# A change to a kernel

A Trainium2 kernel in raw Bass. Each change is traced through the code before it is run; then its result is given, and at the end why.

## The inputs

From the reference program:

~~~python
kernel_name = 'mk_pixart_seq_d4_seqx_r4_d05e4d'
~~~

The reference program's inputs, by name, type and shape:

~~~text
x: float32 [2, 1024, 256]
ctx_1024: float32 [2, 64, 256]
cond_1024: float32 [2, 256]
L0_xcond_Wq: float32 [256, 256]
L0_xcond_bq: float32 [256]
L0_xcond_Wkv: float32 [256, 512]
L0_xcond_bkv: float32 [512]
L0_xcond_Wp: float32 [256, 256]
L0_xcond_bp: float32 [256]
L0_xcond_Wss_q: float32 [256, 512]
L0_xcond_bss_q: float32 [512]
L0_xcond_Wss_kv: float32 [256, 512]
L0_xcond_bss_kv: float32 [512]
L1_xcond_ln_gamma: float32 [256]
L1_xcond_ln_beta: float32 [256]
L1_xcond_Wq: float32 [256, 256]
L1_xcond_Wk: float32 [256, 256]
L1_xcond_Wv: float32 [256, 256]
L1_xcond_router_W: float32 [768, 3]
L1_xcond_router_b: float32 [3]
L1_xcond_e_w1: float32 [3, 768, 512]
L1_xcond_e_b1: float32 [3, 512]
L1_xcond_e_w2: float32 [3, 512, 256]
L1_xcond_e_b2: float32 [3, 256]
L1_xcond_gate_w1: float32 [768, 256]
L1_xcond_gate_b1: float32 [256]
L1_xcond_gate_w2: float32 [256, 256]
L1_xcond_gate_b2: float32 [256]
L1_xcond_out_w: float32 [256, 256]
L1_xcond_out_b: float32 [256]
L2_xcond_W_mod: float32 [256, 1536]
L2_xcond_b_mod: float32 [1536]
L2_xcond_W_qkv: float32 [256, 768]
L2_xcond_b_qkv: float32 [768]
L2_xcond_W_proj: float32 [256, 256]
L2_xcond_b_proj: float32 [256]
L2_xcond_W_qc: float32 [256, 256]
L2_xcond_b_qc: float32 [256]
L2_xcond_W_kvc: float32 [256, 512]
L2_xcond_b_kvc: float32 [512]
L2_xcond_W_cproj: float32 [256, 256]
L2_xcond_b_cproj: float32 [256]
L2_xcond_W_mlp1: float32 [256, 1024]
L2_xcond_b_mlp1: float32 [1024]
L2_xcond_W_mlp2: float32 [1024, 256]
L2_xcond_b_mlp2: float32 [256]
L3_xcond_w_ada: float32 [256, 2304]
L3_xcond_b_ada: float32 [2304]
L3_xcond_w_qkv: float32 [256, 768]
L3_xcond_b_qkv: float32 [768]
L3_xcond_w_so: float32 [256, 256]
L3_xcond_b_so: float32 [256]
L3_xcond_w_q: float32 [256, 256]
L3_xcond_b_q: float32 [256]
L3_xcond_w_kv: float32 [256, 512]
L3_xcond_b_kv: float32 [512]
L3_xcond_w_co: float32 [256, 256]
L3_xcond_b_co: float32 [256]
L3_xcond_w_m1: float32 [256, 2048]
L3_xcond_b_m1: float32 [2048]
L3_xcond_w_m2: float32 [1024, 256]
L3_xcond_b_m2: float32 [256]
~~~

## The kernel

This version passes the check below. Parts that the changes do not touch are left out, as marked.

~~~python
from contextlib import ExitStack
import numpy as np
import concourse.bass as bass
import concourse.mybir as mybir
F32 = mybir.dt.float32
F32R = mybir.dt.float32r
ALU = mybir.AluOpType
ACT = mybir.ActivationFunctionType
X = mybir.AxisListType.X
P = 128
D = 256
KC = D // P
B = 2
L = 1024
T = L // P
NB = 2
TB = T // NB
BLK = TB * P
# ... lines 19 to 21 left out
S = 64
SHIFT = 64
E = 3
RH = 512
MC = E * RH // P
HID = 1024
NC_HID = HID // P
# ... lines 29 to 35 left out
M_SH_A, M_SC_A, M_G_A, M_SH_M, M_SC_M, M_G_M = 8, 10, 12, 14, 16, 18
M3_SH_SA, M3_SC_SA, M3_G_SA, M3_SH_CA, M3_SC_CA, M3_G_CA, M3_SH_ML, M3_SC_ML, M3_G_ML = range(20, 38, 2)
N_MOD = 38
M_BG = 38
# ... lines 40 to 42 left out
N_MC = 62
C_BQ0, C_BP0, C_BK0, C_GAMMA, C_BETA, C_GB2, C_OUTB = range(62, 76, 2)
C_BQ2, C_BK2, C_BQC, C_BKC, C_BCP, C_BM1 = 76, 78, 80, 82, 84, 86
C_BQ3, C_BK3, C_BQ3C, C_BK3C, C_BM13 = 94, 96, 98, 100, 102
# ... lines 47 to 52 stand in the diff
KA = 4 * HD
# ... lines 54 to 58 left out
N_UNIT = T * KC
N_CU = NB * KC
# ... lines 61 to 69 left out
def build(nc, out, g):
    es = ExitStack()
    with es:
# ... lines 73 to 85 left out
        def sem(name):
            return es.enter_context(nc.semaphore(name))
        ident = keep("ident", [P, P])
# ... lines 89 to 100 left out
        colT = keep("colT", [P, N_COL])
# ... lines 102 to 108 left out
        mod = keep("mod", [P, N_MC])
# ... lines 110 to 117 left out
        hT = keep("hT", [P, NB, KC, BLK])
        s_st = at("s_st", [P, 16], F32, top[0])
        st = keep("st", [P, NB, TB, 6])
        mv = keep("mv", [P, NB, TB, 2])
        ve = keep("ve", [P, NB, TB])
        rstd = keep("rstd", [P, NB, TB])
# ... lines 124 to 135 left out
        RF = region(48 * 1024)
# ... lines 137 to 144 left out
        (wq0, wp0, w1, w2, wv2, wg1, wg2, wout, wqk2), e0 = weights(RA, [
            ("wq0", [P, KC, D]), ("wp0", [P, KC, D]), ("w1", [P, E, KC, RH]),
            ("w2", [P, MC, D]), ("wv2", [P, KC, D]), ("wg1", [P, KC, D]), ("wg2", [P, KC, D]), ("wout", [P, KC, D]),
            ("wqk2", [P, KC, 2 * D])])
        assert e0 <= RC1
        (wproj, wqc, wcp, wm1, wm2, wqkv3, wso, wq3, wco), e1 = weights(RC1, [
            ("wproj", [P, KC, D]), ("wqc", [P, KC, D]), ("wcp", [P, KC, D]), ("wm1", [P, KC, HID]),
            ("wm2", [P, NC_HID, D]), ("wqkv3", [P, KC, 3 * D]), ("wso", [P, KC, D]), ("wq3", [P, KC, D]),
            ("wco", [P, KC, D])])
# ... lines 154 to 170 left out
        xhat = at("xhat", [P, T, D], F32, RF)
        yT = at("yT", [P, NB, KC, BLK], F32, RF)
        qT = at("qT", [P, NB, KC, BLK], F32, RF + 8 * K1)
        oT = at("oT", [P, NB, KC, BLK], F32, RF + 8 * K1)
# ... lines 175 to 191 left out
        gT = at("gT", [P, NB, KC, BLK], F32, RC2 + 12 * K1)
# ... lines 193 to 196 left out
        rT = [at("rT_0", [P, KC, BLK], F32, RF + 44 * K1), at("rT_1", [P, KC, BLK], F32, RC2 + 20 * K1)]
        w1p = [at("w1hi", [P, E, KC, RH], F32R, RC1), at("w1lo", [P, E, KC, RH], F32R, RA + 4 * K1)]
        w2p = [at("w2hi", [P, MC, D], F32R, RC1 + 12 * K1), at("w2lo", [P, MC, D], F32R, RA + 16 * K1)]
        hs1 = at("hs1", [P, NB, KC, BLK], F32R, RC1 + 24 * K1)
# ... lines 201 to 213 left out
        hs = at("hs", [P, NB, 2, KC, BLK], F32R, RF + 24 * K1)
# ... lines 215 to 221 left out
        hs3 = [at("hs3_0", [P, KC, BLK], F32R, RF + 44 * K1), at("hs3_1", [P, KC, BLK], F32R, RF + 32 * K1)]
# ... lines 223 to 228 left out
        ps = es.enter_context(nc.psum_tensor("ps", [P, 8, 512], F32))
# ... lines 230 to 237 left out
        ve_ready, rstd_ready, xhat_ready = sem("ve_ready"), sem("rstd_ready"), sem("xhat_ready")
        ln_turned, hT_ready = sem("ln_turned"), sem("hT_ready")
        q_done, qT_ready = sem("q_done"), sem("qT_ready")
        kblk_ready, kpair_ready, cm_ready, cm_read, cm_turned, maxT_ready, cs_ready, cs_exp, csum_done, cpv_done, co_ready = (sem(n) for n in (
# ... lines 242 to 244 left out
        y_done, yT_ready, y_turned, x_final = sem("y_done"), sem("yT_ready"), sem("y_turned"), sem("x_final")
        p1s_done, p1_sub, p1_exp, p1_ready, p1_turned, p1T_hi, p1T_ready, vw_hi, vw_ready = (sem(n) for n in (
            "p1s_done", "p1_sub", "p1_exp", "p1_ready", "p1_turned", "p1T_hi", "p1T_ready", "vw_hi", "vw_ready"))
        lg_done, lg_sub, lg_exp, lg_ready, lg_turned, pT_made = (sem(n) for n in (
            "lg_done", "lg_sub", "lg_exp", "lg_ready", "lg_turned", "pT_made"))
# ... lines 250 to 255 stand in the diff
            "h1_done", "h1_act", "h1_ready", "w2_done"))
        h2_done, h2_ready, w22_done = sem("h2_done"), sem("h2_ready"), sem("w22_done")
        h3_done, h3_read, w32_done = sem("h3_done"), sem("h3_read"), sem("w32_done")
        w3_hi, w3_split, hs3_hi, hs3_lo, h3_hi = sem("w3_hi"), sem("w3_split"), sem("hs3_hi"), [sem("hs3_lo0"), sem("hs3_lo1")], sem("h3_hi")
# ... lines 260 to 266 left out
        qk3_done, qk3_ready, v3_done, v3_ready, v3_clear = (sem(n) for n in (
            "qk3_done", "qk3_ready", "v3_done", "v3_ready", "v3_clear"))
# ... lines 269 to 295 left out
        def _(sp):
# ... lines 297 to 367 left out
            sp.wait_ge(out_stored[1], B * 48 + 1)
# ... lines 369 to 384 stand in the diff
            pe.transpose(ps[:, 0, 0:N_COL], s_rows[0:N_COL, :], ident[0:N_COL, 0:N_COL]).then_inc(set_pe, 1)
# ... lines 386 to 467 left out
            with pe.Fori(0, B) as b:
                def keep_busy(bank, times):
# ... lines 470 to 495 stand in the diff
                        if j % 2:
# ... lines 497 to 540 left out
                    query(i, 0, col, wq)
                    ln(norm, 1)
# ... lines 543 to 550 stand in the diff
                    pe.wait_ge(qT_ready, b * 2 * N_Q + 2 * i + 2)
# ... lines 552 to 564 left out
                    sums(3)
# ... lines 566 to 579 stand in the diff
                        for c in range(KC):
                            ins = pe.matmul(ps[:, 3 + k, t * (S + E):(t + 1) * (S + E)], hT[:, k, c, t * P:(t + 1) * P], kw[:, c, :],
# ... lines 582 to 634 left out
                def routed_out(k):
                    pe.wait_ge(re_done, j0 + E * k + E)
# ... lines 637 to 644 stand in the diff
                        pe.wait_ge(hs1_hi, b * NB + k + 1)
                    if n >= 2:
                        pe.wait_ge(h1_act, n0 + n - 1)
                    cols = slice(m % 4 * P, (m % 4 + 1) * P)
# ... lines 649 to 657 left out
                def expert_out(n):
# ... lines 659 to 666 left out
                    for c in range(KC):
                        for i, (w_, part) in enumerate(((w2p[0], rhi[n % 4][:, :]), (w2p[1], rhi[n % 4][:, :]), (w2p[0], rlo[:, n % 4, :]))):
                            ins = pe.matmul(ps[:, 6 - 2 * (j % 2) + c, :], w_[:, m, c * P:(c + 1) * P], part,
                                            start=n % 4 == 0 and i == 0, stop=n % 4 == 3 and i == 2)
                    ins.then_inc(w2_done, 1)
                residual(0, 1, True)
                evidence_scores(0)
                gate_tokens(0)
                turn_evidence(0)
                pe.wait_ge(e_split, b * 2 + 2)
# ... lines 677 to 683 left out
                for n in range(2, 2 * MC + 2):
# ... lines 685 to 716 left out
                    elif n == 15:
                        routed_out(0)
                    elif n == 17:
                        residual(1, 0, True, bank=2)
# ... lines 721 to 727 stand in the diff
# ... lines 728 to 785 left out
                def finish(p):
                    bank = take()
                    pe.wait_ge(acc_read, b * NP + p + 1)
# ... lines 789 to 795 stand in the diff
# ... lines 796 to 829 left out
# ... lines 830 to 840 stand in the diff
                context_attention(1, 3, 8, wqc, 3, wcp)
                TERMS = ((0, 0), (1, 0), (0, 1))
                n0 = b * 2 * NC_HID
                def hidden_features(k, m):
                    for wp, sp in TERMS:
# ... lines 846 to 851 stand in the diff
                def hidden_out(k, m):
                    for j in range(KC):
                        for wp, sp in TERMS:
                            ins = pe.matmul(ps[:, 4 + 2 * k + j, :], w2s[:, wp, m, j * P:(j + 1) * P], gelus[sp][:, m % 4, :],
                                            start=m == 0 and (wp, sp) == (0, 0), stop=m == NC_HID - 1 and sp == 1)
# ... lines 857 to 863 stand in the diff
# ... lines 864 to 871 left out
                        if k == 0 and m == 5:
                            ln(4, 1, bank=6)
                        if k == 1 and m == 4:
                            residual(4, 0, True, bank=4)
# ... lines 876 to 887 stand in the diff
                        for c in range(KC):
                            ins = pe.matmul(ps[:, 4 * k + t // 2, t % 2 * D:(t % 2 + 1) * D], hT[:, k, c, t * P:(t + 1) * P],
# ... lines 890 to 894 left out
                u0 = b * N_UNIT
# ... lines 896 to 934 left out
                for u in range(N_UNIT):
# ... lines 936 to 940 left out
                    if u == N_UNIT - 3:
                        pe.wait_ge(ws_read, u0 + N_UNIT - 1)
                        residual(5, 0, False, wso, (wo_ready, u0 + N_UNIT // 2), bank=0)
                residual(5, 0, True)
                residual(5, 1, False, wso, (wo_ready, u0 + N_UNIT))
                t0 = b * T
                def top_scores(t):
                    if t % TB == 0:
                        pe.wait_ge(qT_ready, b * 2 * N_Q + 4 + t // TB + 1)
# ... lines 950 to 974 left out
                def top_turn_outputs(t):
                    pe.wait_ge(to_ready, t0 + t + 1)
                    for c in range(KC):
                        ins = pe.transpose(ps[:, 2, c * P:(c + 1) * P], o_tok[:, t % 2, c * P:(c + 1) * P], ident[:, :])
                    ins.then_inc(to_turned, 1)
# ... lines 980 to 1002 stand in the diff
                        halves(TERMS, True)
# ... lines 1004 to 1031 left out
                keep_busy(5, 4)
                top_turn_outputs(3)
                residual(6, 0, False, wco, (toT_ready, t0 + TB), bank=6)
                top_scores(6)
                residual(6, 0, True, bank=6)
                top_turn(4)
                top_values(4)
                top_scores(7)
                top_turn_outputs(4)
# ... lines 1041 to 1060 left out
                down(4)
                top_turn_outputs(7)
                residual(6, 1, False, wco, (toT_ready, t0 + T), bank=2)
                up(5)
                residual(6, 1, True, bank=2)
                up(6)
                up(7)
                down(5)
                ln(7, 1, 2)
                down(6)
                for n in range(NC_HID, 2 * NC_HID + 2):
                    if n < 2 * NC_HID:
                        up(n)
                    if n == NC_HID:
                        down(n - 1)
                    if n == NC_HID + 2:
                        residual(7, 0, True, bank=6)
                    if n >= NC_HID + 2:
                        down(n - 2)
                residual(7, 1, True, bank=0)
        @block.scalar
        def _(act):
            def affine(dst, src, scale, bias):
                return act.activation(dst, src, ACT.Identity, bias=bias, scale=scale)
# ... lines 1085 to 1119 left out
            with act.Fori(0, B) as b:
                act.wait_ge(begun, b + 1)
# ... lines 1122 to 1154 stand in the diff
                        act.wait_ge(cm_turned, h0 + k + 1)
                        act.activation(maxT[:, k, :], ps[:, 6 * k, :], ACT.Copy).then_inc(maxT_ready, 1)
# ... lines 1157 to 1168 left out
                    exp(1)
# ... lines 1170 to 1180 stand in the diff
                    act.activation(p1[:, k, :, 0, :], p1[:, k, :, 0, :], ACT.Exp, scale=L1_SCALE).then_inc(p1_exp, 1)
# ... lines 1182 to 1268 left out
                for n in range(-LEAD, UNITS):
# ... lines 1270 to 1279 left out
                    if u == 13 and p >= 1:
                        scored += 1
# ... lines 1282 to 1294 stand in the diff
                    act.wait_ge(done, n0 + k * NC_HID + NC_HID)
                    residual(k, 4 + 2 * k, scale, bias)
                for n in range(NB * NC_HID):
# ... lines 1298 to 1306 left out
                    if n == NC_HID + 1:
                        mlp_out(w22_done, 0, M_G_M, mod[:, M_BG + 2:M_BG + 2 + KC])
                    if n == NC_HID + 7:
# ... lines 1310 to 1319 stand in the diff
                ln(5, 1, (mod, M3_SC_SA, M3_SH_SA))
                u0 = b * N_UNIT
# ... lines 1322 to 1333 left out
                for u in range(N_UNIT):
                    if u + 1 < N_UNIT:
                        window_copy(u + 1)
# ... lines 1337 to 1344 stand in the diff
                    if t >= 3:
                        act.wait_ge(tp_turned, 2 * t0 + 2 * t - 4)
                    act.activation(prob3[:, t % 3, :], ps[:, 0:2, :].rearrange("p a n -> p (a n)"), ACT.Copy).then_inc(ts_read, 1)
# ... lines 1348 to 1350 left out
                def turned(t):
                    for half in range(2):
# ... lines 1353 to 1355 left out
                        act.activation(probT[:, t % 2, 4 * half:4 * half + 4, :], ps[:, 2 + half, :].rearrange("p (j q) -> p j q", q=P), ACT.Copy).then_inc(tpT_ready, 1)
                def outputs3(t):
# ... lines 1358 to 1365 stand in the diff
                    if m >= 4:
# ... lines 1367 to 1369 left out
                    col = C_BM13 + NC_HID + m
# ... lines 1371 to 1439 left out
        def _(dve):
            steps = [0]
            def link(ins):
                steps[0] += 1
                ins.then_inc(dve_step, 1)
                dve.wait_ge(dve_step, steps[0])
# ... lines 1446 to 1516 left out
            with dve.Fori(0, B) as b:
                dve.sem_clear(dve_step)
                steps[0] = 0
                def statistics(i, k):
# ... lines 1521 to 1525 left out
                    link(ins)
                    dve.tensor_scalar(ve[:, k, :], mv[:, k, :, 1], EPS5 if i < 2 else EPS6, None, ALU.add).then_inc(ve_ready, 1)
# ... lines 1528 to 1541 stand in the diff
                    link(residual(i, 1))
# ... lines 1543 to 1646 left out
                def add_expert(j):
# ... lines 1648 to 1652 left out
                    for c in range(KC):
                        col = C_B2 + KC * e + c
                        ins = dve.scalar_tensor_tensor(rT[k][:, c, :] if e == 0 else rtmp[:, :], ps[:, 6 - 2 * (j % 2) + c, :], colT[:, col:col + 1],
                                                       p_bc[:, k, e, :], ALU.add, ALU.mult)
                        if e:
                            link(ins)
                            ins = dve.tensor_tensor(rT[k][:, c, :], rT[k][:, c, :], rtmp[:, :], ALU.add)
                            if c == 0:
# ... lines 1661 to 1670 stand in the diff
                evidence_divide(0)
# ... lines 1672 to 1683 left out
                for n in range(NB * MC):
# ... lines 1685 to 1720 left out
                    elif n == 21:
# ... lines 1722 to 1728 stand in the diff
                normalise(2, 1)
                u0 = b * N_RING
# ... lines 1731 to 1772 left out
# ... lines 1773 to 1779 stand in the diff
                    dve.tensor_tensor(gelus[1][:, n % 4, :], gelu[:, n % 4, :], gelus[0][:, n % 4, :].bitcast(F32), ALU.subtract).then_inc(h2_lo, 1)
# ... lines 1781 to 1828 left out
                for u in range(N_UNIT):
                    if u + 2 < N_UNIT:
                        window_centre(u + 2)
                    window_divide(u)
                link(residual(5, 0))
                statistics(6, 0)
                normalise(6, 0)
                link(residual(5, 1))
# ... lines 1837 to 1864 left out
                def mask(t):
                    dve.wait_ge(top_exp, t0 + t + 1)
                    dve.scalar_tensor_tensor(prob3[:, t % 3, :], taken[:, t % 2, :], LOWEST, prob3[:, t % 3, :], ALU.is_equal, ALU.mult).then_inc(top_ready, 1)
                def divide(t):
# ... lines 1869 to 1875 stand in the diff
                    dve.wait_ge(h3_read, n0 + n + 1)
                    dve.tensor_tensor(gate3[k][:, m % 4, :], gate3[k][:, m % 4, :], up3[k][:, m % 4, :], ALU.mult).then_inc(prod_dve, 1)
# ... lines 1878 to 1881 left out
                def add(k, bank):
                    link(residual(6, k, bank))
                    statistics(7, k)
                for t in range(T):
                    best(t)
                    if t == TB + 1:
                        add(0, 6)
                    mark(t)
                    if t in (TB, TB + 1):
                        divide(t - 1)
# ... lines 1892 to 1896 left out
                    mark_next(t)
                    mask(t)
                divide(7)
                times(5)
                add(1, 2)
                product_lo(5)
                times(6)
                normalise(7, 1)
                product_lo(6)
# ... lines 1906 to 1908 left out
                for n in range(NC_HID, 2 * NC_HID):
                    times(n)
                    if n > NC_HID:
                        product_lo(n - 1)
                    if n == NC_HID + 2:
                        residual(7, 0, 6).then_inc(x_final, 1)
                product_lo(2 * NC_HID - 1)
                residual(7, 1, 0).then_inc(x_final, 1)
                dve.wait_ge(x_final, b * NB + NB)
        @block.gpsimd
        def _(pool):
# ... lines 1920 to 1925 left out
            with pool.Fori(0, B) as b:
                def ln(i, blocks=range(NB)):
                    for k in blocks:
# ... lines 1929 to 1935 stand in the diff
# ... lines 1936 to 1938 left out
                for i, (parts, w, dims) in enumerate(((w1p, w1, "p e c n -> p (e c n)"), (w2p, w2, "p m n -> p (m n)"))):
                    hi, lo, whole = (t[(slice(None),) * len(t.shape)].rearrange(dims) for t in (parts[0], parts[1], w))
# ... lines 1941 to 1959 left out
                def maximum_rows(p):
                    pool.wait_ge(st_read, b * N_KEY + key_entries(p))
                    pool.sem_inc(passed, 1)
                    for e in range(2):
                        for i in range(2):
                            r = 64 * e + 3 * HD + i
                            o = (2 * e + i) * T
# ... lines 1967 to 1973 stand in the diff
# ... lines 1974 to 1981 left out
                for p in range(NP):
                    maximum_rows(p)
                    if p == 0:
                        for qk in range(2):
                            pool.wait_ge(hi_ready, b * 2 * KC + 2 + qk + 1)
                            pool.tensor_tensor(dense[2 * qk + 1][:, :], full[qk], dense[2 * qk][:, :].bitcast(F32), ALU.subtract).then_inc(lo_ready, 1)
                    if p >= 1 and p + 3 < NP:
# ... lines 1989 to 1995 stand in the diff
                    pool.tensor_copy(parts[:, 0, :, :], w[:, :, :]).then_inc(w_hi, 1)
                    pool.wait_ge(w_hi, b * 2 + i + 1)
                    pool.tensor_tensor(parts[:, 1, :, :], w[:, :, :], parts[:, 0, :, :].bitcast(F32), ALU.subtract).then_inc(w_split, 1)
                def split3(i, hi, lo, whole):
                    pool.tensor_copy(hi, whole).then_inc(w3_hi, 1)
                    pool.wait_ge(w3_hi, b * 3 + i + 1)
                    pool.tensor_tensor(lo, whole, hi.bitcast(F32), ALU.subtract).then_inc(w3_split, 1)
                pool.wait_ge(rc2_ld, b * 32 + 32)
# ... lines 2004 to 2010 stand in the diff
                ln(5, (0,))
# ... lines 2012 to 2017 left out
                u0 = b * N_UNIT
# ... lines 2019 to 2028 left out
                def centre(t):
                    pool.wait_ge(top_marked, t0 + t + 1)
# ... lines 2031 to 2037 stand in the diff
                    pool.wait_ge(h3_read, n0 + n + 1)
                    pool.tensor_tensor(gate3[0][:, n % 4, :], gate3[0][:, n % 4, :], up3[0][:, n % 4, :], ALU.mult).then_inc(prod_pool, 1)
# ... lines 2040 to 2098 left out
~~~

## The check

Each version is built for the chip and then run in the instruction-level simulator with its race detector on. The run must end, and the outputs must be finite and agree with the reference within bounds. A version can fail by a data race, a semaphore race, a deadlock, NaN or inf, wrong values, a read of memory that it has not written, or a refusal by the build. The simulator fills memory that was never written with NaN and refuses most reads of bytes that still belong to an earlier tile. The race detector takes semaphore waits and drains, with what follows from them, as order. Queue order serves between TensorE's matmuls and transposes, except in the row-tile case below; on another engine it does not order a compute instruction's write after an earlier compute instruction's read, whatever the distance. It also counts as data races, when nothing orders them, two engines on one PSUM bank and 32-partition quadrant, reads included; two matmuls from different row tiles of one tiling mode into one bank and quadrant; and two Pool instructions in which different Q7 cores both read or both write the same 16 partitions, the cores being counted from each operand's start partition. A wait on an engine's compute instruction covers its earlier compute instructions. Most reads of SBUF or PSUM bytes last written under another tensor's name are refused, padding included.

## Change 1, to the kernel above

~~~diff
--- before.py
+++ after.py
@@ -47,6 +47,7 @@
 C_COND, C_B2 = 118, 122
 N_COL = 128
 N_LN, N_Q, N_RES = 8, 3, 8
+N_HT = 2 * N_LN + 2
 NP = H // 2
 N_RING = 2 + H * T + NP
 N_KEY = 4 * T * NP + NP
@@ -250,6 +251,7 @@
         g0_done, g1_done, g1_ready, g2_done, gT_ready, pbc_done, pbc_ready = (sem(n) for n in (
             "g0_done", "g1_done", "g1_ready", "g2_done", "gT_ready", "pbc_done", "pbc_ready"))
         e_hi, e_split, hs1_hi, hs1_lo, re_done = (sem(n) for n in ("e_hi", "e_split", "hs1_hi", "hs1_lo", "re_done"))
+        hs2_hi = sem("hs2_hi")
         ot_turned, passed = sem("ot_turned"), sem("passed")
         fill_ld, spread_ld, mrow_ld = sem("fill_ld"), [sem(f"spread_ld{i}") for i in range(4)], [sem("mrow_ld0"), sem("mrow_ld1")]
         h1_done, h1_act, h1_ready, w2_done = (sem(n) for n in (
@@ -369,16 +371,12 @@
             sp.wait_ge(ra_ld, (B + 1) * N_RA)
         @block.tensor
         def _(pe):
-            def linear(bank, w, m, src):
+            def linear(bank, w, m, src, each=None):
                 for c in range(KC):
+                    if each is not None:
+                        pe.wait_ge(each[0], each[1] + c + 1)
                     ins = pe.matmul(ps[:, bank, :], w[:, c, m * P:(m + 1) * P], src[:, c, :],
                                     start=c == 0, stop=c == KC - 1)
-                return ins
-            def turn_block(k, src, bank=None):
-                bank = 4 * k if bank is None else bank
-                for c in range(KC):
-                    for t in range(TB):
-                        ins = pe.transpose(ps[:, bank + c, t * P:(t + 1) * P], src[:, TB * k + t, c * P:(c + 1) * P], ident[:, :])
                 return ins
             pe.wait_ge(ident_ld, 16)
             pe.wait_ge(rows_ld, 29 * 16)
@@ -470,26 +468,31 @@
                     for _ in range(times):
                         pe.matmul(ps[:, bank, :], filler[:, 0:P], filler[:, :], start=True, stop=True)
                 def ln(i, k, bank=None):
-                    pe.wait_ge(xhat_ready, b * 2 * N_LN + 2 * i + k + 1)
-                    turn_block(k, xhat, bank).then_inc(ln_turned, 1)
+                    bank = 4 * k if bank is None else bank
+                    for t in range(TB):
+                        pe.wait_ge(xhat_ready, b * 2 * N_LN * TB + (2 * i + k) * TB + t + 1)
+                        for c in range(KC):
+                            ins = pe.transpose(ps[:, bank + c, t * P:(t + 1) * P], xhat[:, TB * k + t, c * P:(c + 1) * P], ident[:, :])
+                    ins.then_inc(ln_turned, 1)
                 def query(i, k, ln_i, w):
-                    pe.wait_ge(hT_ready, b * (2 * N_LN + 2) + ln_i + k + 1)
-                    linear(4 * k + 2, w, 0, hT[:, k])
+                    linear(4 * k + 2, w, 0, hT[:, k], (hT_ready, b * 2 * N_HT + 2 * (ln_i + k))).then_inc(q_done, 1)
                     linear(4 * k + 3, w, 1, hT[:, k]).then_inc(q_done, 1)
-                def residual(i, k, turn, w=None, o_wait=None, src=oT, bank=None):
+                def residual(i, k, turn, w=None, o_wait=None, src=oT, bank=None, each=None):
                     if not turn:
                         bank = 4 * k + 2 if bank is None else bank
-                        pe.wait_ge(*o_wait)
-                        linear(bank, w, 0, src[:, k])
+                        if o_wait is not None:
+                            pe.wait_ge(*o_wait)
+                        linear(bank, w, 0, src[:, k], each).then_inc(y_done, 1)
                         linear(bank + 1, w, 1, src[:, k]).then_inc(y_done, 1)
                     else:
                         bank = 4 * k if bank is None else bank
-                        pe.wait_ge(yT_ready, b * 2 * N_RES + 2 * i + k + 1)
-                        for t in range(TB):
-                            for c in range(KC):
+                        for c in range(KC):
+                            pe.wait_ge(yT_ready, b * 4 * N_RES + 2 * (2 * i + k) + c + 1)
+                            for t in range(TB):
                                 ins = pe.transpose(ps[:, bank + t // 2, t % 2 * D + c * P:t % 2 * D + (c + 1) * P],
                                                    yT[:, k, c, t * P:(t + 1) * P], ident[:, :])
-                        ins.then_inc(y_turned, 1)
+                                if c == KC - 1 and t % 2:
+                                    ins.then_inc(y_turned, 1)
                 def context_attention(i, norm, col, wq, step, w):
                     t0, h0, u0 = b * T + T // 2 * i, b * 2 * NB + NB * i, b * 2 * N_CU + N_CU * i
                     def token_scores(j):
@@ -543,8 +546,7 @@
                     pe.wait_ge(qT_ready, b * 2 * N_Q + 2 * i + 1)
                     pe.wait_ge(kpair_ready, b * 2 + i + 1)
                     token_scores(0)
-                    pe.wait_ge(hT_ready, b * (2 * N_LN + 2) + col + 2)
-                    linear(6, wq, 0, hT[:, 1])
+                    linear(6, wq, 0, hT[:, 1], (hT_ready, b * 2 * N_HT + 2 * (col + 1))).then_inc(q_done, 1)
                     token_scores(1)
                     linear(7, wq, 1, hT[:, 1]).then_inc(q_done, 1)
                     turn_maxima(0)
@@ -566,14 +568,14 @@
                     values(3)
                     residual(step, 0, False, w, (co_ready, u0 + 2), bank=6)
                     residual(step, 0, True, bank=2)
-                    residual(step, 1, False, w, (co_ready, u0 + 4), bank=4)
-                    ln(step + 1, 0)
+                    residual(step, 1, False, w, bank=4, each=(co_ready, u0 + KC))
+                    ln(step + 1, 0, bank=2)
                 pe.wait_ge(ra_ld, b * N_RA + N_RA)
                 pe.wait_ge(begun, b + 1)
                 context_attention(0, 0, 0, wq0, 0, wp0)
                 n0, j0 = b * 2 * MC, b * 2 * E
                 def evidence_scores(k):
-                    pe.wait_ge(hT_ready, b * (2 * N_LN + 2) + 2 + k + 1)
+                    pe.wait_ge(hT_ready, b * 2 * N_HT + 2 * (2 + k + 1))
                     if k == 1:
                         pe.wait_ge(hs1_hi, b * NB + NB)
                     for t in range(TB):
@@ -637,8 +639,7 @@
                     if k == 0:
                         pe.wait_ge(gT_ready, b * NB + NB)
                     for m in range(KC):
-                        ins = linear(2 + 4 * k + m, wout, m, rT[k])
-                    ins.then_inc(y_done, 1)
+                        linear(2 + 4 * k + m, wout, m, rT[k]).then_inc(y_done, 1)
                 def hidden_tokens(n):
                     k, m = n // MC, n % MC
                     if m == 0:
@@ -721,7 +722,7 @@
                     elif n == 20:
                         ln(2, 0, bank=2)
                 def values(k):
-                    pe.wait_ge(hT_ready, b * (2 * N_LN + 2) + 4 + k + 1)
+                    pe.wait_ge(hT_ready, b * 2 * N_HT + 2 * (4 + k + 1))
                     for t in range(TB):
                         for c in range(KC):
                             ins = pe.matmul(ps[:, 4 * k + 2 + t // 2, t % 2 * D:(t % 2 + 1) * D], hT[:, k, c, t * P:(t + 1) * P],
@@ -789,7 +790,7 @@
                     for j in range(TB):
                         ins = pe.transpose(ps[:, bank, j * P:(j + 1) * P], accS[:, p % 2, j * P:(j + 1) * P], ident[:, :])
                     ins.then_inc(ring_ready, 1)
-                pe.wait_ge(hT_ready, b * (2 * N_LN + 2) + 6)
+                pe.wait_ge(hT_ready, b * 2 * N_HT + 12)
                 for qk in range(2):
                     queries_keys(0, qk, take(), (1,)).then_inc(ring_ready, 1)
                 values(1)
@@ -830,11 +831,13 @@
                 assert uses == [N_RING] and keys == [N_KEY]
                 for k in range(NB):
                     pe.wait_ge(ring_read, b * N_RING + N_RING)
-                    turn_block(k, xhat).then_inc(ot_turned, 1)
+                    for c in range(KC):
+                        for t in range(TB):
+                            ins = pe.transpose(ps[:, 4 * k + c, t * P:(t + 1) * P], xhat[:, TB * k + t, c * P:(c + 1) * P], ident[:, :])
+                        ins.then_inc(ot_turned, 1)
                 pe.wait_ge(rc1_ld, b * 9 * 16 + 9 * 16)
-                residual(2, 0, False, wproj, (hT_ready, b * (2 * N_LN + 2) + 7), hT)
-                pe.wait_ge(hT_ready, b * (2 * N_LN + 2) + 8)
-                linear(6, wproj, 0, hT[:, 1])
+                residual(2, 0, False, wproj, src=hT, each=(hT_ready, b * 2 * N_HT + 12))
+                linear(6, wproj, 0, hT[:, 1], (hT_ready, b * 2 * N_HT + 14)).then_inc(y_done, 1)
                 residual(2, 0, True)
                 linear(7, wproj, 1, hT[:, 1]).then_inc(y_done, 1)
                 residual(2, 1, True)
@@ -846,6 +849,8 @@
                         if m == 0 and sp == 1:
                             pe.wait_ge(hs_lo, b * NB + k + 1)
                         for c in range(KC):
+                            if m == 0 and (wp, sp) == (0, 0):
+                                pe.wait_ge(hs2_hi, b * NB * KC + k * KC + c + 1)
                             ins = pe.matmul(ps[:, m % 4, :], w1s[:, wp, c, m * P:(m + 1) * P], hs[:, k, sp, c, :],
                                             start=(wp, sp, c) == (0, 0, 0), stop=(sp, c) == (1, KC - 1))
                     ins.then_inc(h2_done, 1)
@@ -857,7 +862,6 @@
                     ins.then_inc(w22_done, 1)
                 pe.wait_ge(w_split, b * 2 + 2)
                 for k in range(NB):
-                    pe.wait_ge(hT_ready, b * (2 * N_LN + 2) + 10 + k + 1)
                     for m in range(NC_HID + 2):
                         n = k * NC_HID + m
                         if m < NC_HID:
@@ -876,12 +880,10 @@
                         if k == 1 and m == 7:
                             ln(5, 0, bank=4)
                 def window_queries_keys(k):
-                    pe.wait_ge(hT_ready, b * (2 * N_LN + 2) + 12 + k + 1)
                     for m in range(2 * KC):
-                        ins = linear(4 * k + m, wqkv3, m, hT[:, k])
+                        linear(4 * k + m, wqkv3, m, hT[:, k], (hT_ready, b * 2 * N_HT + 2 * (12 + k)) if m == 0 else None).then_inc(qk3_done, 1)
                         if k == 0 and m == 1:
                             residual(4, 1, True)
-                    ins.then_inc(qk3_done, 1)
                 def window_v(k):
                     pe.wait_ge(qk3_ready, b * NB + k + 1)
                     for t in range(TB):
@@ -980,23 +982,23 @@
                 n0 = b * NB * NC_HID
                 def up(n):
                     k, m = n // NC_HID, n % NC_HID
-                    def halves(terms, inc):
+                    def halves(terms, inc, each=False):
                         for i in range(2):
                             for wp, part in terms:
                                 src = hTlo[:, k] if part else hs3[k]
                                 for c in range(KC):
+                                    if each and (i, wp) == (0, 0):
+                                        pe.wait_ge(hs3_hi, b * NB * KC + k * KC + c + 1)
                                     ins = pe.matmul(ps[:, 4 + i, :], w3ap[wp][:, c, (NC_HID * i + m) * P:(NC_HID * i + m + 1) * P], src[:, c, :],
                                                     start=(wp, part, c) == (0, 0, 0), stop=(part, c) == (1, KC - 1))
                             if inc:
                                 ins.then_inc(h3_done, 1)
-                    if m == 0:
-                        pe.wait_ge(hs3_hi, b * NB + k + 1)
                     if n == 0:
                         pe.wait_ge(w3_split, b * 3 + 3)
                     else:
                         pe.wait_ge(h3_read, n0 + n)
                     if m == 0:
-                        halves(TERMS[0:2], False)
+                        halves(TERMS[0:2], False, True)
                         pe.wait_ge(hs3_lo[k], b + 1)
                         halves(TERMS[2:], True)
                     else:
@@ -1122,33 +1124,33 @@
                 def ln(i, k, cols, bank=None):
                     bank = 4 * k if bank is None else bank
                     act.wait_ge(ln_turned, b * 2 * N_LN + 2 * i + k + 1)
+                    def evict(dst, c):
+                        if cols is None:
+                            return act.activation(dst, ps[:, bank + c, :], ACT.Copy)
+                        table, scale, bias = cols
+                        return affine(dst, ps[:, bank + c, :], table[:, scale + c:scale + c + 1], table[:, bias + c:bias + c + 1])
+                    def high(c):
+                        return hs1[:, k, c, :] if i == 1 else hs[:, k, 0, c, :] if i == 4 else hs3[k][:, c, :]
+                    if i in (4, 7):
+                        for c in range(KC):
+                            evict(high(c), c).then_inc(hs2_hi if i == 4 else hs3_hi, 1)
                     for c in range(KC):
-                        if cols is None:
-                            ins = act.activation(hT[:, k, c, :], ps[:, bank + c, :], ACT.Copy)
-                        else:
-                            table, scale, bias = cols
-                            ins = affine(hT[:, k, c, :], ps[:, bank + c, :], table[:, scale + c:scale + c + 1], table[:, bias + c:bias + c + 1])
-                        if i == 4:
-                            ins = affine(hs[:, k, 0, c, :], ps[:, bank + c, :], table[:, scale + c:scale + c + 1], table[:, bias + c:bias + c + 1])
-                    ins.then_inc(hT_ready, 1)
+                        evict(hT[:, k, c, :], c).then_inc(hT_ready, 1)
                     if i == 1:
                         for c in range(KC):
-                            ins = affine(hs1[:, k, c, :], ps[:, bank + c, :], table[:, scale + c:scale + c + 1], table[:, bias + c:bias + c + 1])
+                            ins = evict(high(c), c)
                         ins.then_inc(hs1_hi, 1)
-                    if i == 7:
-                        for c in range(KC):
-                            ins = affine(hs3[k][:, c, :], ps[:, bank + c, :], table[:, scale + c:scale + c + 1], table[:, bias + c:bias + c + 1])
-                        ins.then_inc(hs3_hi, 1)
                 def query(i, k, col):
-                    act.wait_ge(q_done, b * 2 * N_Q + 2 * i + k + 1)
                     for c in range(KC):
+                        act.wait_ge(q_done, b * 4 * N_Q + 2 * (2 * i + k) + c + 1)
                         ins = affine(qT[:, k, c, :], ps[:, 4 * k + 2 + c, :], 1.0, colT[:, col + c:col + c + 1])
                     ins.then_inc(qT_ready, 1)
-                def residual(k, bank, scale, bias):
+                def residual(k, bank, scale, bias, done=None):
                     for c in range(KC):
-                        ins = affine(yT[:, k, c, :], ps[:, bank + c, :], 1.0 if scale is None else mod[:, scale + c:scale + c + 1],
-                                     bias[:, c:c + 1])
-                    ins.then_inc(yT_ready, 1)
+                        if done is not None:
+                            act.wait_ge(y_done, b * 24 + 2 * done + c + 1)
+                        affine(yT[:, k, c, :], ps[:, bank + c, :], 1.0 if scale is None else mod[:, scale + c:scale + c + 1],
+                               bias[:, c:c + 1]).then_inc(yT_ready, 1)
                 def context_attention(i, norm, norm_cols, col, done, scale, bias, next_ln, cols):
                     h0, u0 = b * 2 * NB + NB * i, b * 2 * N_CU + N_CU * i
                     def maxima(k):
@@ -1170,11 +1172,9 @@
                     maxima(1)
                     exp(2)
                     exp(3)
-                    act.wait_ge(y_done, b * 12 + done + 1)
-                    residual(0, 6, scale, bias)
-                    act.wait_ge(y_done, b * 12 + done + 2)
-                    residual(1, 4, scale, bias)
-                    ln(next_ln, 0, cols)
+                    residual(0, 6, scale, bias, done)
+                    residual(1, 4, scale, bias, done + 1)
+                    ln(next_ln, 0, cols, 2)
                 context_attention(0, 0, (mod, M_SC_Q, M_SH_Q), C_BQ0, 0, None, colT[:, C_BP0:C_BP0 + KC], 1, (colT, C_GAMMA, C_BETA))
                 def evidence_exp(k):
                     act.wait_ge(p1_sub, b * NB + k + 1)
@@ -1282,13 +1282,11 @@
                         turned[p - 1] = scored
                 outputs(NP - 1)
                 for k in range(NB):
-                    act.wait_ge(ot_turned, b * NB + k + 1)
                     for c in range(KC):
-                        ins = act.activation(hT[:, k, c, :], ps[:, 4 * k + c, :], ACT.Copy)
-                    ins.then_inc(hT_ready, 1)
+                        act.wait_ge(ot_turned, b * NB * KC + k * KC + c + 1)
+                        act.activation(hT[:, k, c, :], ps[:, 4 * k + c, :], ACT.Copy).then_inc(hT_ready, 1)
                 for k in range(NB):
-                    act.wait_ge(y_done, b * 12 + 4 + k + 1)
-                    residual(k, 4 * k + 2, M_G_A, mod[:, M_BG:M_BG + KC])
+                    residual(k, 4 * k + 2, M_G_A, mod[:, M_BG:M_BG + KC], 4 + k)
                 context_attention(1, 3, None, C_BQC, 6, None, colT[:, C_BCP:C_BCP + KC], 4, (mod, M_SC_M, M_SH_M))
                 n0 = b * NB * NC_HID
                 def mlp_out(done, k, scale, bias):
@@ -1310,10 +1308,11 @@
                         ln(5, 0, (mod, M3_SC_SA, M3_SH_SA), 4)
                 mlp_out(w22_done, 1, M_G_M, mod[:, M_BG + 2:M_BG + 2 + KC])
                 def window_queries_keys(k):
-                    act.wait_ge(qk3_done, b * NB + k + 1)
                     for m in range(KC):
+                        act.wait_ge(qk3_done, b * NB * 4 + 4 * k + m + 1)
                         affine(qT[:, k, m, :], ps[:, 4 * k + m, :], 1.0, colT[:, C_BQ3 + m:C_BQ3 + m + 1])
                     for m in range(KC):
+                        act.wait_ge(qk3_done, b * NB * 4 + 4 * k + KC + m + 1)
                         ins = affine(kT3[:, k, m, :], ps[:, 4 * k + KC + m, :], 1.0, colT[:, C_BK3 + m:C_BK3 + m + 1])
                     ins.then_inc(qk3_ready, 1)
                 window_queries_keys(0)
@@ -1337,8 +1336,7 @@
                     if u + 2 < N_UNIT:
                         window_exp(u + 2)
                 for k in range(NB):
-                    act.wait_ge(y_done, b * 12 + 8 + k + 1)
-                    residual(k, 6 * k, M3_G_SA, mod[:, M_BG + 4:M_BG + 4 + KC])
+                    residual(k, 6 * k, M3_G_SA, mod[:, M_BG + 4:M_BG + 4 + KC], 8 + k)
                 t0 = b * T
                 def top_copy(t):
                     act.wait_ge(ts_ready, t0 + t + 1)
@@ -1358,8 +1356,7 @@
                     act.wait_ge(to_turned, t0 + t + 1)
                     act.activation(oT[:, t // TB, :, t % TB * P:(t % TB + 1) * P], ps[:, 2, 0:D].rearrange("p (c q) -> p c q", c=KC), ACT.Copy).then_inc(toT_ready, 1)
                 def residual6(k, bank):
-                    act.wait_ge(y_done, b * 12 + 10 + k + 1)
-                    residual(k, bank, M3_G_CA, mod[:, M_BG + 6:M_BG + 6 + KC])
+                    residual(k, bank, M3_G_CA, mod[:, M_BG + 6:M_BG + 6 + KC], 10 + k)
                 def hidden(n):
                     k, m = n // NC_HID, n % NC_HID
                     act.wait_ge(h3_done, 2 * n0 + 2 * n + 1)
@@ -1528,14 +1525,14 @@
                 def normalise(i, k):
                     dve.wait_ge(rstd_ready, b * 2 * N_LN + 2 * i + k + 1)
                     for t in range(TB):
-                        ins = dve.tensor_scalar(xhat[:, TB * k + t, :], x[:, TB * k + t, :], mv[:, k, t, 0:1], rstd[:, k, t:t + 1], ALU.subtract, ALU.mult)
-                    ins.then_inc(xhat_ready, 1)
+                        dve.tensor_scalar(xhat[:, TB * k + t, :], x[:, TB * k + t, :], mv[:, k, t, 0:1], rstd[:, k, t:t + 1], ALU.subtract, ALU.mult).then_inc(xhat_ready, 1)
                 def residual(i, k, bank=None):
                     bank = 4 * k if bank is None else bank
-                    dve.wait_ge(y_turned, b * 2 * N_RES + 2 * i + k + 1)
-                    return dve.tensor_tensor(x[:, TB * k:TB * (k + 1), :].rearrange("p t d -> p (t d)"),
-                                             x[:, TB * k:TB * (k + 1), :].rearrange("p t d -> p (t d)"),
-                                             ps[:, bank:bank + 2, :].rearrange("p a n -> p (a n)"), ALU.add)
+                    for j in range(TB // 2):
+                        dve.wait_ge(y_turned, b * 4 * N_RES + 2 * (2 * i + k) + j + 1)
+                        two = x[:, TB * k + 2 * j:TB * k + 2 * j + 2, :].rearrange("p t d -> p (t d)")
+                        ins = dve.tensor_tensor(two, two, ps[:, bank + j, :], ALU.add)
+                    return ins
                 def residual_norm(i):
                     link(residual(i, 0))
                     statistics(i + 1, 0)
@@ -1661,10 +1658,9 @@
                                 link(ins)
                     ins.then_inc(re_done, 1)
                 def gated(k):
-                    dve.wait_ge(y_done, b * 12 + 2 + k + 1)
                     for m in range(KC):
-                        ins = dve.scalar_tensor_tensor(yT[:, k, m, :], ps[:, 2 + 4 * k + m, :], colT[:, C_OUTB + m:C_OUTB + m + 1], gT[:, k, m, :], ALU.add, ALU.mult)
-                    ins.then_inc(yT_ready, 1)
+                        dve.wait_ge(y_done, b * 24 + 2 * (2 + k) + m + 1)
+                        dve.scalar_tensor_tensor(yT[:, k, m, :], ps[:, 2 + 4 * k + m, :], colT[:, C_OUTB + m:C_OUTB + m + 1], gT[:, k, m, :], ALU.add, ALU.mult).then_inc(yT_ready, 1)
                 link(residual(0, 1))
                 evidence_centre(0)
                 statistics(1, 1)
@@ -1722,7 +1718,7 @@
                         add_expert(4)
                 add_expert(5)
                 gated(1)
-                dve.wait_ge(yT_ready, b * 2 * N_RES + 4)
+                dve.wait_ge(yT_ready, b * 4 * N_RES + 8)
                 add_v2(0)
                 link(residual(1, 1))
                 statistics(2, 1)
@@ -1773,7 +1769,7 @@
                 context_attention(1, 3)
                 n0 = b * NB * NC_HID
                 def tokens_lo(k):
-                    dve.wait_ge(hT_ready, b * (2 * N_LN + 2) + 10 + k + 1)
+                    dve.wait_ge(hT_ready, b * 2 * N_HT + 2 * (10 + k + 1))
                     dve.tensor_tensor(hs[:, k, 1, :, :], hT[:, k, :, :], hs[:, k, 0, :, :].bitcast(F32), ALU.subtract).then_inc(hs_lo, 1)
                 def hidden_lo(n):
                     dve.wait_ge(h2_ready, n0 + n + 1)
@@ -1869,7 +1865,7 @@
                     outputs(t, 3, t0, tpv_done, to_turned, to_ready)
                 n0 = b * NB * NC_HID
                 def tokens3_lo(k):
-                    dve.wait_ge(hs3_hi, b * NB + k + 1)
+                    dve.wait_ge(hT_ready, b * 2 * N_HT + 2 * (16 + k + 1))
                     dve.tensor_tensor(hTlo[:, k, :, :], hT[:, k, :, :], hs3[k][:, :, :].bitcast(F32), ALU.subtract).then_inc(hs3_lo[k], 1)
                 def times(n):
                     k, m = n // NC_HID, n % NC_HID
@@ -1929,7 +1925,7 @@
                         pool.wait_ge(ve_ready, b * 2 * N_LN + 2 * i + k + 1)
                         pool.tensor_tensor(rstd[:, k, :], ve[:, k, :], minus_half[:, :], ALU.pow).then_inc(rstd_ready, 1)
                 ln(0)
-                pool.wait_ge(xhat_ready, b * 2 * N_LN + 2)
+                pool.wait_ge(xhat_ready, b * 2 * N_LN * TB + 2 * TB)
                 pool.tensor_copy(vw[:, :], vw2[:, b, :]).then_inc(vw_hi, 1)
                 pool.wait_ge(vw_hi, b + 1)
                 pool.tensor_tensor(vw[S:2 * S, :], vw2[S:2 * S, b, :], vw[S:2 * S, :].bitcast(F32), ALU.subtract).then_inc(vw_ready, 1)
@@ -1967,7 +1963,7 @@
                             pool.dma_start(qx[r:r + 1, p % 4, :].rearrange("r (t c) -> r t c", c=P), mxT[o:o + T, p % 2, :]).then_inc(mrow_ld[p % 2], 16)
                 pool.wait_ge(h1_done, b * NB * MC + NB * MC)
                 pool.wait_ge(w2_done, b * NB * MC + NB * MC)
-                pool.wait_ge(y_turned, b * 2 * N_RES + 4)
+                pool.wait_ge(y_turned, b * 4 * N_RES + 8)
                 pool.sem_inc(passed, 1)
                 pool.memset(v2[:, :, H * VS:], 0.0)
                 pool.memset(v2[:, :, 0:H * VS].rearrange("p t (h d) -> p t h d", d=VS)[:, :, :, HD:VS], 1.0).then_inc(v2_clear, 1)
@@ -1989,7 +1985,7 @@
                         spread(p + 3)
                 ln(3)
                 pool.wait_ge(pv2_done, b * T * NP + T * NP)
-                pool.wait_ge(xhat_ready, b * 2 * N_LN + 8)
+                pool.wait_ge(xhat_ready, b * 2 * N_LN * TB + 8 * TB)
                 pool.wait_ge(rc1_ld, b * 9 * 16 + 9 * 16)
                 pool.sem_inc(passed, 1)
                 for i, (parts, w) in enumerate(((w1s, wm1), (w2s, wm2))):
@@ -2004,7 +2000,7 @@
                 pool.wait_ge(w_split, b * 2 + 2)
                 pool.sem_inc(passed, 1)
                 split3(0, w3ap[0][:, :, :], w3ap[1][:, :, :], w3a[:, :, :])
-                pool.wait_ge(q_done, b * 2 * N_Q + 4)
+                pool.wait_ge(q_done, b * 4 * N_Q + 8)
                 pool.sem_inc(passed, 1)
                 split3(1, w3b_hi[0][:, :, :], w3b_lo[:, 0:NC_HID // 2, :], w3b[:, 0:NC_HID // 2, :])
                 ln(4)
@@ -2031,7 +2027,7 @@
                     sc = prob3[:, t % 3, :].rearrange("p (h s) -> p h s", s=S)
                     pool.tensor_tensor(sc, sc, m8[:, t % 2, :, 0].unsqueeze(2).broadcast_to([P, H, S]), ALU.subtract).then_inc(top_sub, 1)
                 def tokens3_lo(k):
-                    pool.wait_ge(hs3_hi, b * NB + k + 1)
+                    pool.wait_ge(hT_ready, b * 2 * N_HT + 2 * (16 + k + 1))
                     pool.tensor_tensor(hTlo[:, k, :, :], hT[:, k, :, :], hs3[k][:, :, :].bitcast(F32), ALU.subtract).then_inc(hs3_lo[k], 1)
                 n0 = b * NB * NC_HID
                 def times(n):
~~~

### Trace

1. The diff in order.
   - Adds `N_HT` = 18 and the semaphore `hs2_hi`.
   - PE `linear` gains a wait per c. `turn_block` is inlined.
   - PE `ln` waits `xhat_ready` per t.
   - `query`, `residual` and the k=1 query increment `q_done`/`y_done` per output bank.
   - PE `residual` turn waits `yT_ready` per c and increments `y_turned` per bank.
   - `ln(step + 1, 0)` moves from banks 0-1 to 2-3, on PE and ACT.
   - The `hT_ready` counts double in `evidence_scores`, `values` and `linear`.
   - `ot_turned` is counted per c. `residual(2, ...)` waits per c.
   - `hidden_features` waits `hs2_hi` in place of `hT_ready`. `qk3_done` is counted per m. `up` waits `hs3_hi` per c.
   - ACT `ln` writes the high parts first for i = 4 and 7. ACT `query` and `residual` count per c.
   - DVE `normalise` increments per t, `residual` adds per bank, `gated` counts per m.
   - `tokens_lo`, `tokens3_lo` and the pool waits are rescaled.

2. Do the counts agree?
   - `hT_ready`: eight norms with two blocks plus two `ot` blocks make 18 block events, each worth KC = 2, so 36 = `2 * N_HT` per b. `ln(4, 0)` is block 10, so `tokens_lo(0)` waits 22; blocks 0 to 10 give 22.
   - `xhat_ready`: 16 blocks × 4 = 64 = `2 * N_LN * TB`.
   - `q_done`: 6 × 2 = 12 = `4 * N_Q`.
   - `y_done`: 12 events × 2 = 24. `yT_ready` and `y_turned`: 16 × 2 = 32 = `4 * N_RES`.
   - `qk3_done`: 4 per k, 8 per b, which is `NB * 4`.
   
   The counts close for b = 0 and b = 1.

3. Does DVE `residual` read banks too early? PE increments `y_turned` at `if c == KC - 1 and t % 2`: t = 1 after bank+0 has received both c, t = 3 after bank+1. DVE waits j+1 before `ps[:, bank + j, :]`. The Trainium skill's PSUM page says MATMULs start and complete in program order, so the count at t = 1 covers the c = 0 transposes of t = 0 and 1. Closed.

4. Is the moved `ln(step + 1, 0, bank=2)` safe? Banks 2-3 last held `residual(step, 0, True, bank=2)`, read by the DVE add. `normalise(step+1, 0)` comes after that add through `link` and the statistics, and PE waits `xhat_ready`. ACT passes 2 to `ln(next_ln, 0, cols, 2)`, so both sides name the same banks. Closed.

5. Does `hidden_features` overwrite bank 2 or 3 while ACT still evicts `hT` for `ln(4, 0)`? m = 0 uses bank 0 and waits `hs2_hi` 1 and 2. At sp = 1 it then waits `hs_lo`, which follows `tokens_lo`, which waits `hT_ready` 22. Both evictions of banks 2 and 3 are finished before m = 2 writes bank 2. The same `hs_lo` wait covers the later reads. Closed by `pe.wait_ge(hs_lo, b * NB + k + 1)`.

6. Who writes `hs` and `hs3` before the first read? ACT `evict(high(c), c)` writes through the same name and then increments. DVE or Pool reads them after `hT_ready`, whose increments follow the high-part writes on ACT, and a wait on an engine's compute instruction covers its earlier compute instructions. Closed.

7. Does the new per-c turn in PE `residual` still protect the source banks? The former line waited one `yT_ready`, set after both ACT evictions. Now the c = 0 pass runs after the first eviction alone, yet `for t in range(TB)` writes `ps[:, bank + t // 2, ...]`, that is bank+0 for t = 0, 1 and bank+1 for t = 2, 3. The question is whether bank+1 can still be the ACT source of c = 1.

8. First context, b = 0.
   - PE runs `residual(step, 1, False, w, bank=4, ...)`: linear 0 to bank 4, linear 1 to bank 5.
   - ACT runs `residual(1, 4, scale, bias, done + 1)`. c = 0 reads bank 4 and sets `yT_ready` to 3; c = 1 reads bank 5 and sets it to 4.
   - PE next runs `ln(1, 0, bank=2)`, then `residual(0, 1, True)`, whose default bank is 4.
   - With 2*(2*0+1) = 2, c = 0 waits `yT_ready` >= 3. Transposes t = 0 and 1 write bank 4, already read. Transposes t = 2 and 3 write bank 5, columns 0-127 and 256-383. Only `yT_ready` 4, waited at c = 1, would order them after the ACT read of bank 5.

9. Does another wait close it? The PE instructions between are those of `ln(1, 0)`, which wait `xhat_ready` from DVE `normalise(1, 0)`. That comes from `residual(0, 0)` on DVE and from `yT_ready` 2, and the printed lines give it no dependence on the second ACT activation of block 1. The ACT `ln(1, 0)` follows on ACT but PE does not wait for it here. The ACT read of bank 5 and the PE write to bank 5 on the same quadrants are unordered. The skill's PSUM page says TensorE writing and ScalarE reading one bank × quadrant at once raises `PSUM_COLLISION`; the write can also destroy columns ACT has yet to read.

10. The pattern recurs. `residual(5, 0, ..., bank=0)` turns by default into banks 0-1, while ACT reads `6 * k` = 0, 1. `residual(6, 0)` uses bank 6 for both sides, and `residual(6, 1)` uses bank 2 for both. In `residual(1, 0, True, bank=2)`, DVE `gated(0)` reads bank 3 for m = 1 while the c = 0 pass writes it. Where linear and turn banks differ, as in `residual(2, k)` (4k+2 against 4k), the change is sound.

11. Do semaphore races or a deadlock come earlier? `yT_ready` is raised by ACT and DVE, but `gated(0)` waits on `y_done` of `routed_out`, which PE issues after `residual(0, 1, True)` waited for `yT_ready` 4. Each awaited increment precedes its wait in the printed streams, so no cycle shows.

12. Weighing: the counts are consistent and the operands legal. The unordered PE write against the ACT read of bank 5 in the first residual turn of block 1 exists on every schedule in terms of order, and is met early in the first batch. The forecast is a data race on PSUM.

Verdict before the run: it fails with a data race (chance of passing: 4 in 100).

### Result

The version failed with a data race.

~~~text
PsumBankConflict: PSUM bank conflict (core 0): PE WRITE(ps) and the earlier Activation READ(ps) both use PSUM bank 5, partitions 0-31, and nothing orders them: the earlier instruction is Activation instruction #59 and engine PE is only synchronized with Activation instructions through #58.
Prior Instruction I-6410 : ACT Activation wait:S[y_done]>=R[Activation_tmp_6407] out=[dt.float32@yT_141_set+1536:[[2048, 128], [1, 512]]] in=[dt.float32@ps_set+2560:[[4096, 128], [1, 512]], dt.float32@colT_62_set+65:[[128, 128], [1, 1]], 1, 0] func=ActivationFunctionType.Identity  update:S[yT_ready]++1
Current Instruction I-850 :  PE Matmult out=[dt.float32@ps_set+2560:[[4096, 128], [1, 128]]] in=[dt.float32@ident_49_set:[[128, 128], [1, 128]], dt.float32@yT_141_set+1280:[[2048, 128], [1, 128]]] start_tensor_calc=True stop_tensor_calc=True is_transpose=True tile_size=(128, 128) tile_position=(0, 0) 
~~~

## Trying a fix

Steps 7 to 9 found it: I-850 is the c = 0 transpose at t = 2, I-6410 (#59) the c = 1 read. Bank+1 needs both counts. Same slip: `evidence_scores(0)` writes bank 3 without `hs1_hi`, while ACT's moved `ln(1, 0)` still evicts `hs1` from it.

~~~diff
--- before.py
+++ after.py
@@ -487,11 +487,12 @@
                     else:
                         bank = 4 * k if bank is None else bank
-                        for c in range(KC):
-                            pe.wait_ge(yT_ready, b * 4 * N_RES + 2 * (2 * i + k) + c + 1)
-                            for t in range(TB):
-                                ins = pe.transpose(ps[:, bank + t // 2, t % 2 * D + c * P:t % 2 * D + (c + 1) * P],
-                                                   yT[:, k, c, t * P:(t + 1) * P], ident[:, :])
-                                if c == KC - 1 and t % 2:
-                                    ins.then_inc(y_turned, 1)
+                        for j in range(TB // 2):
+                            for c in range(KC):
+                                if j == 0:
+                                    pe.wait_ge(yT_ready, b * 4 * N_RES + 2 * (2 * i + k) + c + 1)
+                                for t in range(2 * j, 2 * j + 2):
+                                    ins = pe.transpose(ps[:, bank + j, t % 2 * D + c * P:t % 2 * D + (c + 1) * P],
+                                                       yT[:, k, c, t * P:(t + 1) * P], ident[:, :])
+                            ins.then_inc(y_turned, 1)
                 def context_attention(i, norm, col, wq, step, w):
                     t0, h0, u0 = b * T + T // 2 * i, b * 2 * NB + NB * i, b * 2 * N_CU + N_CU * i
@@ -577,6 +578,5 @@
                 def evidence_scores(k):
                     pe.wait_ge(hT_ready, b * 2 * N_HT + 2 * (2 + k + 1))
-                    if k == 1:
-                        pe.wait_ge(hs1_hi, b * NB + NB)
+                    pe.wait_ge(hs1_hi, b * NB + k + 1)
                     for t in range(TB):
                         for c in range(KC):
~~~

Each bank is now written only after the source read that shares it, and `y_turned` still rises twice per block. The added `hs1_hi` wait cannot deadlock: ACT raises it inside the same `ln(1, k)` that raised `hT_ready`. The remaining risk is `up(0)`, which now starts on `hs3_hi` before the `hT` evictions; the bank of `ln(7, 0)` is not printed, though likely outside 4 and 5. Other left-out bank uses could also hide a fault. Chance of passing: 77 in 100.

The patched version passed the check.

The run confirms both hunks together; neither was tested alone, and the patched version was not run on a chip. By the printed lines it cures the fault. It gives up the overlap of the second bank's c = 0 transposes with the second eviction, needlessly for `residual(2, k)`, whose turn banks differ from its source. No run reported the `hs1_hi` pair. The remark on the bank of `ln(7, 0)` guesses at left-out lines.

## Why change 1 failed

The deciding rule is the check's: two engines on one PSUM bank and quadrant need an order, reads included. Before the change, one `yT_ready` came after both evictions and covered both banks. For `ln(1, 0)`, banks 0 and 1 kept the eviction away from bank 3. The Trainium skill's PSUM page says such overlap raises PSUM_COLLISION with wrong data, so a chip would be harmed if the timing overlaps (not run).

The trace in hindsight. The forecast was right. Step 4's "Closed" is false: it looks at what banks 2-3 held before, not at who writes them next. `evidence_scores(0)` writes bank 3 and waits for `hs1_hi` only when k = 1, so a second unordered pair stood behind the first; the first run stopped before it, and the patched version orders it. Step 1 is also inexact: `tokens3_lo` is not only rescaled but moves from `hs3_hi` to `hT_ready`. Steps 7 to 9 decided it. Step 9's open point, that nothing else orders the pair, is settled by "only synchronized with Activation instructions through #58". Step 10's further places share the one `residual` helper, so the patched version's new loop order covers them; none was reported by a run of its own. Step 11's claim "Each awaited increment precedes its wait" rests partly on left-out lines; the patched version's run ended without a deadlock, which agrees with it.

To carry over. When one wait after several PSUM evictions is split into a wait per eviction, or evictions move to another bank, check every bank the consumer writes next, not only the data it reads, against the evictions still outstanding.
